# A change to a kernel

A Trainium2 kernel in raw Bass. Each change is traced through the code before it is run; then its result is given, and at the end why.

## The inputs

From the reference program:

~~~python
kernel_name = 'mk_perceiver_d1_seqx_r4_c18f9a'
~~~

The reference program's inputs, by name, type and shape:

~~~text
x: float32 [32, 64, 256]
ctx_1024: float32 [32, 1601, 256]
L0_xattn_W_Q: float32 [256, 256]
L0_xattn_b_Q: float32 [256]
L0_xattn_W_K: float32 [256, 256]
L0_xattn_b_K: float32 [256]
L0_xattn_W_V: float32 [256, 256]
L0_xattn_b_V: float32 [256]
L0_xattn_W_O: float32 [256, 256]
L0_xattn_b_O: float32 [256]
L0_attn_Win: float32 [256, 1024]
L0_attn_bin: float32 [1024]
L0_attn_Wx: float32 [512, 48]
L0_attn_bx: float32 [48]
L0_attn_Wdt: float32 [16, 512]
L0_attn_bdt: float32 [512]
L0_attn_A_log: float32 [512, 16]
L0_attn_Dp: float32 [512]
L0_attn_Wout: float32 [512, 256]
L0_attn_bout: float32 [256]
L0_ffn_router_w: float32 [8, 256]
L0_ffn_router_b: float32 [8]
L0_ffn_w1: float32 [8, 1024, 256]
L0_ffn_b1: float32 [8, 1024]
L0_ffn_w2: float32 [8, 256, 1024]
L0_ffn_b2: float32 [8, 256]
~~~

## The kernel

This version passes the check below. Parts that the changes do not touch are left out, as marked.

~~~python
import concourse.bass as bass
from concourse import mybir
from contextlib import ExitStack
F32 = mybir.dt.float32
F32R = mybir.dt.float32r
ACT = mybir.ActivationFunctionType
ALU = mybir.AluOpType
AX = mybir.AxisListType.X
P = 128
BATCH, LATENTS, DIM = 32, 64, 256
KEYS = 1601
TOK = BATCH * LATENTS
TT = TOK // P
KD = DIM // P
HEADS, HD = 16, 16
HPM = P // HD
GROUPS, HPG = HEADS // 4, 4
SIDE = HPG * HD
GCOLS = HPG * LATENTS
def side(g):
    return slice((g % 2) * SIDE, (g % 2 + 1) * SIDE)
def place(pair):
    g = pair // 2
    return (g % 2) * 4 + (g // 2) * 2 + pair % 2
def column(h):
    g = h // HPG
    return (g % 2) * BANK + (g // 2) * GCOLS + (h % HPG) * LATENTS
BANK = 512
EPS = 1e-5
INNER, STATE, RANK = 512, 16, 16
# ... lines 31 to 38 stand in the diff
class Names:
    pass
def even(n):
    return n + n % 2
def column_tiles(v):
    return v.rearrange("(m p) -> p m", p=P)
LN_GROUPS = TOK // BANK
GT = TT // LN_GROUPS
def nothing(engine, g):
    pass
def normalize_and_transpose(nc, tag, x_tok, xn, xn_T, ident, sp_start=None, pool_start=None,
                            pe_before=nothing, act_before=nothing, dve_before=nothing, pe_after=nothing):
    with ExitStack() as ctx:
        TURNED = 3
        stats = ctx.enter_context(nc.sbuf_tensor(f"{tag}_stats", [P, TT, 6], F32))
        mean_var = ctx.enter_context(nc.sbuf_tensor(f"{tag}_mean_var", [P, TT, 2], F32))
        rstd = ctx.enter_context(nc.sbuf_tensor(f"{tag}_rstd", [P, TT], F32))
        banks = [ctx.enter_context(nc.psum_tensor(f"{tag}_T{i}", [P, BANK], F32)) for i in range(TURNED)]
# ... lines 57 to 96 left out
        def _(pe):
# ... lines 98 to 107 left out
            def after(g):
# ... lines 109 to 111 left out
            for g in range(LN_GROUPS + 1):
# ... lines 113 to 116 left out
                if g > 1:
                    after(g - 2)
            after(LN_GROUPS - 1)
        @block.scalar
        def _(act):
# ... lines 122 to 124 left out
            def copy(g):
                for k in range(KD):
                    n = g * KD + k
                    act.wait_ge(transposed, n + 1)
                    nc.scalar.copy(xn_T[:, k, g * BANK:(g + 1) * BANK], banks[n % TURNED][:, :]).then_inc(copied, 1)
            for g in range(LN_GROUPS):
                act_before(act, g)
                root(g)
                if g >= 1:
                    copy(g - 1)
            copy(LN_GROUPS - 1)
# ... lines 136 to 150 left out
def project_queries(nc, d, s, xn_T):
    with ExitStack() as ctx:
        wq = ctx.enter_context(nc.sbuf_tensor("wq", [P, KD, DIM], F32))
        wk = ctx.enter_context(nc.sbuf_tensor("wk", [P, KD, DIM], F32))
        wv = ctx.enter_context(nc.sbuf_tensor("wv", [P, KD, DIM], F32))
        bq = ctx.enter_context(nc.sbuf_tensor("bq", [P, KD], F32))
        tile_mask = ctx.enter_context(nc.sbuf_tensor("tile_mask", [P, HPM], F32))
        banks = [ctx.enter_context(nc.psum_tensor(f"q_bank{i}", [P, BANK], F32)) for i in range(4)]
        loaded = ctx.enter_context(nc.semaphore("q_loaded"))
        mask_made = ctx.enter_context(nc.semaphore("mask_made"))
        hi_made = ctx.enter_context(nc.semaphore("weights_hi_made"))
        projected = ctx.enter_context(nc.semaphore("q_projected"))
        copied = ctx.enter_context(nc.semaphore("q_copied"))
        block = ctx.enter_context(nc.Block())
        @block.sync
        def _(sp):
            for dst, src in ((wq, d.W_Q), (wk, d.W_K), (wv, d.W_V)):
                sp.dma_start(dst[:, :, :], src.rearrange("(k p) n -> p k n", p=P)).then_inc(loaded, 16)
            sp.dma_start(bq[:, :], column_tiles(d.b_Q), allow_slow_non_contiguous=True).then_inc(loaded, 16)
            sp.dma_start(s.bk[:, :], column_tiles(d.b_K), allow_slow_non_contiguous=True).then_inc(loaded, 16)
        @block.gpsimd
        def _(pool):
            nc.gpsimd.memset(s.one[:, :], 1.0)
            nc.gpsimd.memset(tile_mask[:, :], 1.0).then_inc(mask_made, 1)
            pool.wait_ge(mask_made, 1)
            nc.gpsimd.affine_select(out=tile_mask[:, :], in_=tile_mask[:, :], compare_op=ALU.is_ge,
                                    fill=0.0, base=0, pattern=[[-HD, HPM]], channel_multiplier=1) \
                .then_inc(mask_made, 1)
            pool.wait_ge(mask_made, 2)
            nc.gpsimd.affine_select(out=tile_mask[:, :], in_=tile_mask[:, :], compare_op=ALU.is_ge,
                                    fill=0.0, base=HD - 1, pattern=[[HD, HPM]], channel_multiplier=-1) \
                .then_inc(mask_made, 1)
            pool.wait_ge(mask_made, 3)
            nc.gpsimd.tensor_tensor(s.head_mask[:, :], tile_mask[:, 0:HPG], tile_mask[:, HPG:HPM], ALU.add) \
                .then_inc(mask_made, 1)
        @block.vector
        def _(dve):
            dve.wait_ge(loaded, 80)
            nc.vector.tensor_copy(s.wk_hi[:, :, :], wk[:, :, :]).then_inc(hi_made, 1)
            nc.vector.tensor_copy(s.wv_hi[:, :, :], wv[:, :, :]).then_inc(hi_made, 1)
# ... lines 191 to 194 left out
            for v in s.values:
                nc.vector.memset(v[:, :, :, HD:VW], 1.0)
        @block.tensor
        def _(pe):
            pe.wait_ge(loaded, 80)
            n = 0
            for m in range(KD):
                for c in range(TOK // BANK):
                    if n >= 4:
                        pe.wait_ge(copied, n - 3)
                    for k in range(KD):
                        last = nc.tensor.matmul(banks[n % 4][:, :], wq[:, k, m * P:(m + 1) * P],
                                                xn_T[:, k, c * BANK:(c + 1) * BANK],
                                                start=(k == 0), stop=(k == KD - 1))
                    last.then_inc(projected, 1)
                    n += 1
        @block.scalar
        def _(act):
            n = 0
            for m in range(KD):
                for c in range(TOK // BANK):
                    act.wait_ge(projected, n + 1)
                    nc.scalar.activation(s.queries[:, m, c * BANK:(c + 1) * BANK], banks[n % 4][:, :],
                                         ACT.Identity, bias=bq[:, m:m + 1]).then_inc(copied, 1)
                    n += 1
# ... lines 220 to 255 stand in the diff
def attention(nc, d, s, batches=BATCH):
    with ExitStack() as ctx:
        def sb(name, shape, dt=F32):
            return ctx.enter_context(nc.sbuf_tensor(name, shape, dt))
        def sem(name):
            return ctx.enter_context(nc.semaphore(name))
        ctx_hi = [sb(f"ctx_hi{c}", [P, KD, even(size)], F32R) for c, (_, size) in enumerate(CHUNKS)]
        ctx_lo = [sb(f"ctx_lo{c}", [P, KD, even(size)], F32R) for c, (_, size) in enumerate(CHUNKS)]
        keys_lo = [sb(f"keys_lo{i}", [P, KD, KEYS_EVEN], F32R) for i in range(2)]
        keys_hi = [sb(f"keys_hi{i}", [P, KD, KEYS_EVEN], F32R) for i in range(2)]
        q_part = sb("q_part", [P, KD, LATENTS])
        q_part_hi = sb("q_part_hi", [P, KD, LATENTS], F32R)
        q_part_lo = sb("q_part_lo", [P, KD, LATENTS], F32R)
        q_lo = [sb(f"q_lo{i}", [P, KD, GCOLS], F32R) for i in range(2)]
        q_hi = [sb(f"q_hi{i}", [P, KD, GCOLS], F32R) for i in range(2)]
        max_part = [sb(f"max_part{i}", [P, HEADS // 2, len(CHUNKS)]) for i in range(2)]
        neg_max = sb("neg_max", [P, P])
        own_pair = sb("own_pair", [P, 4])
        shifts = sb("shifts", [P, BANK], F32R)
        ones = sb("ones_row", [P, P], F32R)
        probs = [sb(f"probs{i}", [P, HEADS * LATENTS]) for i in range(2)]
        mixed = [sb(f"mixed{i}", [P, 4 * LATENTS]) for i in range(2)]
        work = [ctx.enter_context(nc.psum_tensor(f"work{i}", [P, BANK], F32)) for i in range(WORK_BANKS)]
        scores = [ctx.enter_context(nc.psum_tensor(f"scores{i}", [P, KD * BANK], F32)) for i in range(2)]
        acc = ctx.enter_context(nc.psum_tensor("acc", [P, BANK], F32))
        ctx_loaded = [sem(f"ctx_loaded{i}") for i in range(2)]
        hi_split = sem("hi_split")
        lo_split = sem("lo_split")
        unit_done = sem("unit_done")
        unit_evacuated = sem("unit_evacuated")
        unit_copied = sem("unit_copied")
        keys_hi_made = sem("keys_hi_made")
        maxima_done = sem("maxima_done")
        q_parted = sem("q_parted")
        q_masked = sem("q_masked")
        scores_ready = sem("scores_ready")
        shift_made = sem("shift_made")
        exp_done = sem("exp_done")
        probs_used = sem("probs_used")
        acc_copied = sem("acc_copied")
# ... lines 296 to 302 stand in the diff
            engine.wait_ge(unit_copied if copied else unit_evacuated, b * len(of_engine) + of_engine.index(u) + 1)
        @block.sync
        def _(sp):
            def load(b):
                for c, (start, size) in enumerate(CHUNKS):
                    g = b * NC + c
                    if not isinstance(b, int) or g >= 2:
                        sp.wait_ge(lo_split, g - 1)
# ... lines 311 to 318 stand in the diff
            def mask_queries(b, par, tokens):
                if not isinstance(b, int) or b >= 1:
                    pool.wait_ge(probs_used, (b - 1) * NT + CREDIT)
                    pool.wait_ge(q_masked, b * 2)
                one = s.one[:, :].rearrange("p (a b) -> p a b", a=1).to_broadcast([P, KD, LATENTS])
                nc.gpsimd.tensor_tensor(q_part[:, :, :], tokens, one, ALU.mult)
                nc.gpsimd.tensor_tensor(q_part_hi[:, :, :], tokens, one, ALU.mult).then_inc(q_parted, 1)
                pool.wait_ge(q_parted, b * 2 + 1)
                nc.gpsimd.tensor_tensor(q_part_lo[:, :, :], q_part[:, :, :], q_part_hi[:, :, :].bitcast(F32), ALU.subtract) \
                    .then_inc(q_parted, 1)
                pool.wait_ge(q_parted, b * 2 + 2)
                shape = [P, KD, HPG, LATENTS]
                for part, masked in ((q_part_hi, q_hi), (q_part_lo, q_lo)):
                    nc.gpsimd.tensor_tensor(
                        masked[par][:, :, :].rearrange("p m (h l) -> p m h l", h=HPG),
                        part[:, :, :].bitcast(F32).rearrange("p m (a l) -> p m a l", a=1).to_broadcast(shape),
                        s.head_mask[:, :].rearrange("p (b h a) -> p b h a", b=1, a=1).to_broadcast(shape), ALU.mult) \
                        .then_inc(q_masked, 1)
            def split(b, c):
                n = even(CHUNKS[c][1])
                pool.wait_ge(hi_split, b * NC + c + 1)
                nc.gpsimd.tensor_tensor(ctx_lo[c][:, :, 0:n], s.ctx_whole[c % 2][:, :, 0:n],
                                        ctx_hi[c][:, :, 0:n].bitcast(F32), ALU.subtract).then_inc(lo_split, 1)
            def prepare(b, par, more=True):
                pool.wait_ge(lo_split, (b + 1) * NC)
                mask_queries(b, par, s.queries[:, :, bass.ds(b * LATENTS, LATENTS)])
                if more:
                    for c in range(NC):
                        split(b + 1, c)
# ... lines 348 to 358 stand in the diff
                n = even(CHUNKS[c][1])
                dve.wait_ge(ctx_loaded[c % 2], (b * (NC // 2) + c // 2 + 1) * 16)
                if not isinstance(b, int) or b >= 1:
                    dve.wait_ge(unit_done, (b - 1) * NU + LAST_OF_CHUNK[c] + 1)
                nc.vector.tensor_copy(ctx_hi[c][:, :, 0:n], s.ctx_whole[c % 2][:, :, 0:n]) \
                    .then_inc(hi_split, 1)
            def unit(b, par, u):
                bank = work[u % WORK_BANKS]
                if UNITS[u][0] == "k":
                    dve.wait_ge(keys_hi_made, b * len(K_UNITS) + K_UNITS.index(u) + 1)
                else:
                    dve.wait_ge(unit_done, b * NU + u + 1)
                if UNITS[u][0] == "k":
                    _, m, c = UNITS[u]
                    start, n = CHUNKS[c][0], even(CHUNKS[c][1])
                    nc.vector.scalar_tensor_tensor(keys_lo[par][:, m, start:start + n], bank[:, 0:n], s.bk[:, m:m + 1],
                                                   keys_hi[par][:, m, start:start + n].bitcast(F32),
                                                   ALU.add, ALU.subtract).then_inc(unit_evacuated, 1)
                elif UNITS[u][0] == "max":
                    _, pair, c = UNITS[u]
                    nc.vector.reduce_max(max_part[par][:, place(pair), c:c + 1], bank[:, 0:CHUNKS[c][1]], AX) \
                        .then_inc(unit_evacuated, 1)
                    if u == LAST_MAX:
                        wait_evacuated(dve, b, u)
                        nc.vector.tensor_reduce(
                            neg_max[:, :].rearrange("p (h x) -> p h x", h=2)[:, :, 0:4],
                            max_part[par][:, :, :].rearrange("p (h x) c -> p h x c", h=2), AX, ALU.max, negate=True) \
                            .then_inc(maxima_done, 1)
                else:
                    shape = [P, 4, P]
                    nc.vector.tensor_tensor(
                        shifts[:, :].rearrange("p (x q) -> p x q", x=4),
                        bank[:, 0:P].rearrange("p (a q) -> p a q", a=1).to_broadcast(shape),
                        own_pair[:, :].rearrange("p (x a) -> p x a", a=1).to_broadcast(shape), ALU.mult) \
                        .then_inc(unit_evacuated, 1)
            def prepare(b, par, more=True):
                for u in range(NU):
                    if UNITS[u][0] not in COPIED_KINDS:
                        unit(b, par, u)
                    if more and u in LAST_OF_CHUNK:
                        split(b + 1, LAST_OF_CHUNK.index(u))
            nc.vector.memset(acc[:, :], 0.0)
            nc.vector.memset(neg_max[:, :], 0.0)
            nc.vector.tensor_tensor(own_pair[:, :], s.ident[:, 0:4], s.ident[:, SIDE:SIDE + 4], ALU.add)
            nc.vector.tensor_copy(ones[:, :], s.one[:, 0:1].to_broadcast([P, P])).then_inc(shift_made, 1)
            dve.wait_ge(shift_made, 1)
# ... lines 405 to 415 stand in the diff
                bank = work[u % WORK_BANKS]
                if UNITS[u][0] == "k":
                    _, m, c = UNITS[u]
                    start, n = CHUNKS[c][0], even(CHUNKS[c][1])
                    act.wait_ge(unit_done, b * NU + u + 1)
# ... lines 421 to 433 stand in the diff
                    n = b * NT + t
                    slot = (par * NT + t) % 2
                    rows = TILES[t][1]
                    act.wait_ge(scores_ready, n + 1)
                    act.wait_ge(probs_used, n + 1)
# ... lines 439 to 445 stand in the diff
                nc.scalar.copy(mixed[par][:, :], acc[:, par * DIM:(par + 1) * DIM]).then_inc(acc_copied, 1)
                act.wait_ge(acc_copied, b + 1 + CREDIT)
                act.dma_start(d.mixed[bass.ds(b, 1), :, :].rearrange("a p n -> p a n"),
                              mixed[par][:, :].rearrange("p (a n) -> p a n", a=1)).then_inc(mixed_stored[par], 16)
            act.sem_inc(exp_done, CREDIT)
            act.sem_inc(acc_copied, CREDIT)
            for par in range(2):
# ... lines 453 to 464 stand in the diff
        def _(pe):
            def unit(b, par, u):
                if UNITS[u] is None:
                    return
                kind = UNITS[u][0]
                bank = work[u % WORK_BANKS]
                if not isinstance(b, int) or b * NU + u - WORK_BANKS >= 0:
                    if u >= WORK_BANKS:
                        wait_evacuated(pe, b, u - WORK_BANKS)
                    else:
                        wait_evacuated(pe, b - 1, min(u + len(UNITS) - WORK_BANKS, NU - 1))
                if kind == "k":
                    _, m, c = UNITS[u]
                    n = even(CHUNKS[c][1])
                    if m == 0:
                        pe.wait_ge(lo_split, b * NC + c + 1)
                    cols = slice(m * P, (m + 1) * P)
                    parts = [(w, x, k) for w, x in ((s.wk_hi, ctx_hi), (s.wk_hi, ctx_lo), (s.wk_lo, ctx_hi))
                             for k in range(KD)]
                    for i, (w, x, k) in enumerate(parts):
# ... lines 485 to 493 stand in the diff
                                 for x, w in ((ctx_hi, s.wv_hi), (ctx_hi, s.wv_lo), (ctx_lo, s.wv_hi))]
                        for n, (x, w, k) in enumerate(parts):
                            last = nc.tensor.matmul(bank[0:rows, i * DIM:(i + 1) * DIM],
                                                    x[c][:, k, at:at + rows], w[:, k, :],
                                                    start=(n == 0), stop=(n == len(parts) - 1))
                elif kind == "max":
                    _, pair, c = UNITS[u]
                    start, size = CHUNKS[c]
                    g, at = pair // 2, (pair % 2) * P
                    if pair == PAIRS[0]:
                        pe.wait_ge(q_masked, b * 2 + 2)
                        wait_evacuated(pe, b, UNITS.index(("k", KD - 1, c)))
                    last = nc.tensor.matmul(bank[:, 0:even(size)], q_hi[par][side(g), g // 2, at:at + P],
                                            keys_hi[par][side(g), g // 2, start:start + even(size)],
                                            start=True, stop=True)
                else:
                    pe.wait_ge(maxima_done, b + 1)
                    last = nc.tensor.matmul(bank[:, 0:P], neg_max[:, :], s.ident[:, :], start=True, stop=True)
                last.then_inc(unit_done, 1)
            def score(b, par, t):
                start, rows = TILES[t]
                bank = scores[(par * NT + t) % 2]
                pe.wait_ge(exp_done, b * NT + t + 1)
# ... lines 517 to 519 left out
                for m in range(KD):
                    for n, (k, q) in enumerate(parts):
                        for g in (2 * m, 2 * m + 1):
                            at = column(g * HPG)
                            last = nc.tensor.matmul(bank[0:rows, at:at + GCOLS], k[par][side(g), m, start:start + rows],
# ... lines 525 to 528 left out
                for h in range(2):
                    last = nc.tensor.matmul(bank[0:rows, h * BANK:(h + 1) * BANK], ones[side(h), 0:rows],
                                            shifts[side(h), :], start=False, stop=True, skip_group_check=True)
                last.then_inc(scores_ready, 1)
            def mix(b, par, t):
                rows = TILES[t][1]
                pe.wait_ge(exp_done, b * NT + t + 1 + CREDIT)
                if t == 0:
                    pe.wait_ge(acc_copied, b + 1)
                    wait_evacuated(pe, b, max(u for u in range(NU) if UNITS[u][0] == "v"))
                p = probs[(par * NT + t) % 2]
                for g in range(GROUPS):
                    for j in range(4):
                        h = 4 * g + j
                        last = nc.tensor.matmul(
                            acc[32 * j:32 * j + VW, par * DIM + g * LATENTS:par * DIM + (g + 1) * LATENTS],
                            s.values[par][0:rows, t, h, :], p[0:rows, column(h):column(h) + LATENTS],
                            start=(t == 0 and g == 0), stop=(t == NT - 1), skip_group_check=True)
# ... lines 547 to 556 stand in the diff
                    score(b + 1, 1 - par, 0)
            pe.sem_inc(probs_used, CREDIT)
# ... lines 559 to 570 stand in the diff
    s = Names()
    s.queries, s.head_mask, s.bk = sb("queries", [P, KD, TOK]), sb("head_mask", [P, HPG]), sb("bk", [P, KD])
# ... lines 573 to 579 stand in the diff
    with ExitStack() as ctx:
        def sb(name, shape, dt=F32):
            return ctx.enter_context(nc.sbuf_tensor(name, shape, dt))
        def sem(name):
            return ctx.enter_context(nc.semaphore(name))
        G = HEADS // 4
        SPREAD_RING, OUTS_RING = 2, 3
        PAIR = P // LATENTS
        CB = BANK // LATENTS
        CT = BANK // P
        mixed = sb("mixed_b", [P, BATCH, G, LATENTS])
        mixed_T = sb("mixed_T", [P, G, TOK])
        row_of = sb("row_of", [P, P, 32])
        inverse = sb("inverse", [P, G * LATENTS])
        wo = sb("wo", [P, G, DIM])
        bv = sb("bv", [P, G])
        bo = sb("bo", [P, DIM])
        spread = [ctx.enter_context(nc.psum_tensor(f"o_spread{i}", [P, PAIR, G * LATENTS], F32)) for i in range(SPREAD_RING)]
        outs = [ctx.enter_context(nc.psum_tensor(f"o_outs{i}", [P, BANK], F32)) for i in range(OUTS_RING)]
        loaded, cleared, sums_loaded = sem("o_loaded"), sem("o_cleared"), sem("o_sums_loaded")
        mixed_loaded = [sem(f"mixed_loaded{c}") for c in range(TOK // BANK)]
# ... lines 601 to 604 left out
        NCH = TOK // BANK
        def sp_start(sp):
            sp.dma_start(inverse[:, :], d.mixed.rearrange("b (j i) n -> b j i n", i=32)[:, :, HD, :]
                         .rearrange("b j n -> (b j) n")).then_inc(sums_loaded, 16)
            for c in range(NCH):
                batches = slice(c * CB, (c + 1) * CB)
                sp.dma_start(mixed[:, batches, :, :].rearrange("p b g l -> p b (g l)"),
                             d.mixed.rearrange("b p n -> p b n")[:, batches, :]).then_inc(mixed_loaded[c], 16)
            load_ssm_weights(sp, d, s)
        def add_values_bias(act, c):
            act.wait_ge(divided, CT * (c + 1))
            for g in range(G):
                part = mixed_T[:, g, c * BANK:(c + 1) * BANK]
                nc.scalar.activation(part, part, ACT.Identity, bias=bv[:, g:g + 1]).then_inc(biased, 1)
        def act_start(act):
            act.dma_start(bo[:, :], d.b_O.rearrange("(a n) -> a n", a=1).to_broadcast([P, DIM])).then_inc(loaded, 16)
            act.wait_ge(cleared, 2)
            for j in range(4):
                rows = slice(32 * j, 32 * j + HD)
                act.dma_start(wo[rows, :, :], d.W_O.rearrange("(g c e) n -> c e g n", c=4, e=HD)[j]) \
                    .then_inc(loaded, 16)
                act.dma_start(bv[rows, :], d.b_V.rearrange("(g c e) -> c e g", c=4, e=HD)[j],
# ... lines 627 to 634 left out
        def pool_start(pool):
# ... lines 636 to 644 left out
            nc.gpsimd.tensor_tensor(s.x_tok[:, :, :], s.x_tok[:, :, :],
                                    bo[:, :].rearrange("p (a n) -> p a n", a=1).to_broadcast([P, TT, DIM]), ALU.add) \
# ... lines 647 to 657 left out
        def project(pe, c):
            pe.wait_ge(biased, G * (c + 1))
            for t in range(CT * c, CT * (c + 1)):
                if t >= OUTS_RING:
                    pe.wait_ge(added, t + 1 - OUTS_RING)
                for g in range(G):
                    last = nc.tensor.matmul(outs[t % OUTS_RING][:, 0:DIM], mixed_T[:, g, t * P:(t + 1) * P], wo[:, g, :],
# ... lines 665 to 684 left out
        def dve_before(dve, c):
# ... lines 686 to 692 left out
            for t in range(CT * c, CT * (c + 1)):
                dve.wait_ge(projected, t + 1)
                nc.vector.tensor_tensor(s.x_tok[:, t, :], s.x_tok[:, t, :], outs[t % OUTS_RING][:, 0:DIM], ALU.add) \
# ... lines 696 to 701 left out
NCH = TOK // BANK
def ssm_weights(nc, ctx, s):
    def sb(name, shape):
        return ctx.enter_context(nc.sbuf_tensor(name, shape, F32))
# ... lines 706 to 728 left out
def ssm_projections(nc, d, s, xn_T):
    with ExitStack() as ctx:
        def sb(name, shape, dt=F32):
            return ctx.enter_context(nc.sbuf_tensor(name, shape, dt))
# ... lines 733 to 738 left out
        z = [sb(f"z{i}", [P, BANK]) for i in range(ZRING)]
        log = [sb(f"log{i}", [P, BANK]) for i in range(RING)]
        lost = [sb(f"lost{i}", [P, BANK]) for i in range(RING)]
        banks = [ctx.enter_context(nc.psum_tensor(f"s_bank{i}", [P, BANK], F32)) for i in range(BANKS)]
# ... lines 743 to 750 left out
        def piece(n):
            m, c = divmod(n, NCH)
            return m, slice(c * BANK, (c + 1) * BANK)
# ... lines 754 to 781 left out
        def _(pe):
            def bank(n):
# ... lines 784 to 793 left out
            def from_tokens(n, m, cols):
                out = bank(n)
# ... lines 796 to 801 left out
            for c in range(NCH):
                cols = slice(c * BANK, (c + 1) * BANK)
                out = bank(XP + c)
# ... lines 805 to 809 left out
            for n in range(PIECES):
                m, cols = piece(n)
                out = bank(DT + n)
# ... lines 813 to 819 left out
        def _(act):
# ... lines 821 to 825 left out
            for c in range(NCH):
                act.wait_ge(filled, XP + c + 1)
                nc.scalar.activation(xp[:, c * BANK:(c + 1) * BANK], banks[(XP + c) % BANKS][0:BC_COLS, :],
# ... lines 829 to 882 left out
def ssm_scan(nc, d, s):
    with ExitStack() as ctx:
        def sb(name, shape, dt=F32):
            return ctx.enter_context(nc.sbuf_tensor(name, shape, dt))
# ... lines 887 to 906 left out
        def each_state(engine, half, body):
# ... lines 908 to 910 left out
            with engine.Fori(0, (STATE - 4) // 2) as i:
# ... lines 912 to 916 left out
        def _(sp):
            sp.dma_start(s.wout[:, :, :], d.Wout.rearrange("(k p) n -> p k n", p=P)).then_inc(wout_loaded, 16)
            sp.dma_start(s.bout[:, :], d.bout.rearrange("(a n) -> a n", a=1).to_broadcast([P, DIM])) \
                .then_inc(wout_loaded, 16)
            for half in range(HALVES):
                cols = slice(half * HALF, (half + 1) * HALF)
                def load(n, par, r):
                    for i, (dst, used, loaded) in enumerate(((b_all, dbx_done, b_loaded), (c_all, hc_done, c_loaded))):
                        at_least(sp, used, r - KI)
                        sp.dma_start(dst[par][:, :], d.bc[i, bass.ds(n, 1), cols].to_broadcast([P, HALF])) \
                            .then_inc(loaded[par], 16)
                each_state(sp, half, load)
# ... lines 929 to 994 left out
        def _(pe):
            pe.wait_ge(skip_made, KI)
            for half in range(HALVES):
                def start_sums():
                    for k in range(KI):
                        if half > 0:
                            pe.wait_ge(y_done, (half - 1) * KI + k + 1)
                        for c in range(HALF // BANK):
                            at = half * HALF + c * BANK
                            nc.tensor.matmul(y[k][:, c * BANK:(c + 1) * BANK], skip[:, k, :], s.xs[:, k, at:at + BANK],
                                             start=True, stop=False)
                def add_up(n, par, r):
                    for k in range(KI):
                        pe.wait_ge(hc_done, r + k + 1)
                        for c in range(HALF // BANK):
                            cols = slice(c * BANK, (c + 1) * BANK)
# ... lines 1011 to 1022 left out
def ssm_output(nc, d, s, xn, xn_T, logits_bank):
    with ExitStack() as ctx:
        RING = 3
        banks = [ctx.enter_context(nc.psum_tensor(f"out_bank{i}", [P, BANK], F32)) for i in range(RING)]
# ... lines 1027 to 1037 left out
        def pe_before(pe, g):
            for t in range(g * GT, (g + 1) * GT):
                if t >= RING:
                    pe.wait_ge(added, t + 1 - RING)
                for k in range(KI):
                    last = nc.tensor.matmul(banks[t % RING][:, 0:DIM], s.y[:, k, t * P:(t + 1) * P], s.wout[:, k, :],
# ... lines 1044 to 1051 left out
        def dve_before(dve, g):
            for t in range(g * GT, (g + 1) * GT):
                dve.wait_ge(bias_added, t + 1)
                dve.wait_ge(projected, t + 1)
                nc.vector.tensor_tensor(s.x_tok[:, t, :], s.x_tok[:, t, :], banks[t % RING][:, 0:DIM], ALU.add) \
# ... lines 1057 to 1061 left out
BLOCKS = (2 * TOK + EXPERTS * (SLOTS - 1)) // SLOTS
ST = SLOTS // P
# ... lines 1064 to 1066 left out
def route(nc, d, s, xn, logits_bank):
    with ExitStack() as ctx:
        def sb(name, shape, dt=F32):
            return ctx.enter_context(nc.sbuf_tensor(name, shape, dt))
        def sem(name):
            return ctx.enter_context(nc.semaphore(name))
        E = EXPERTS
        zeros = sb("zeros", [P, DIM])
# ... lines 1075 to 1083 left out
        before = sb("before", [P, TT, E, E])
# ... lines 1085 to 1110 left out
        read = sb("read", [P, SLOT_TILES])
# ... lines 1112 to 1126 left out
        def _(sp):
            sp.dma_start(rb[:, :], d.router_b.rearrange("(a e) -> a e", a=1).to_broadcast([P, E])).then_inc(loaded, 16)
            for i in range(2):
                sp.dma_start(d.rows[0:2 * TOK, :].rearrange("(t i p) n -> p t i n", p=P, i=2)[:, :, i, :], xn[:, :, :]) \
                    .then_inc(rows_stored, 16)
            sp.wait_ge(zeros_made, 1)
            sp.dma_start(d.rows[2 * TOK:2 * TOK + P, :], zeros[:, :]).then_inc(rows_stored, 16)
            sp.dma_start(s.b1_all[:, :, :], d.b1_T.rearrange("e p k -> p e k")).then_inc(s.biases_loaded, 16)
            sp.dma_start(s.b2_all[:, :, :], d.b2.rearrange("(a e) n -> a e n", a=1).to_broadcast([P, EXPERTS, DIM])) \
# ... lines 1136 to 1183 left out
        def _(dve):
# ... lines 1185 to 1204 left out
            nc.vector.tensor_tensor(before[:, :, :, :], across(L, tee), over(L, tee), ALU.is_gt)
# ... lines 1206 to 1208 left out
            then(nc.vector.tensor_tensor(before[:, :, :, :], before[:, :, :, :], same[:, :, :, :], ALU.add))
            then(nc.vector.tensor_reduce(place[:, :, :], before[:, :, :, :], AX, ALU.add))
# ... lines 1211 to 1238 left out
            for i, (away, pick) in enumerate(((FAR, ALU.min), (-FAR, ALU.max))):
# ... lines 1240 to 1277 left out
def experts(nc, d, s):
    with ExitStack() as ctx:
        def sb(name, shape, dt=F32):
            return ctx.enter_context(nc.sbuf_tensor(name, shape, dt))
# ... lines 1282 to 1288 left out
        w2_hi = [sb(f"w2_hi{i}", [P, KF, DIM], F32R) for i in range(2)]
        w2_lo = [sb(f"w2_lo{i}", [P, KF, DIM], F32R) for i in range(2)]
        b1 = [sb(f"b1_{i}", [P, KF]) for i in range(2)]
        rows = [sb(f"rows{i}", [P, ST, DIM]) for i in range(2)]
# ... lines 1293 to 1296 left out
        y = [sb(f"y_out{i}", [P, ST, DIM]) for i in range(2)]
        up = [ctx.enter_context(nc.psum_tensor(f"up{i}", [P, BANK], F32)) for i in range(QUARTERS)]
        turned = ctx.enter_context(nc.psum_tensor("turned", [P, BANK], F32))
        down = [ctx.enter_context(nc.psum_tensor(f"down{i}", [P, BANK], F32)) for i in range(ST)]
# ... lines 1301 to 1313 left out
        def each_block(engine, body):
            pairs = (BLOCKS - 5) // 2
            body(0, 0, True)
            body(1, 1, True)
            with engine.Fori(0, pairs) as i:
                body(i * 2 + 2, 0, True)
                body(i * 2 + 3, 1, True)
            for j in range(2 * pairs + 2, BLOCKS):
                body(j, j % 2, j + 1 < BLOCKS)
        @block.sync
        def _(sp):
            def load(j, par, more):
                if isinstance(j, int) and j == 0:
                    return
                at_least(sp, w1_split, j - 1)
                at_least(sp, w2_split, j - 1)
                load_weights(sp, d, s, j, par)
            each_block(sp, load)
# ... lines 1332 to 1334 left out
        def _(pool):
            def gather(j, par):
                for t in range(ST):
                    nc.gpsimd.indirect_dma_start(rows[par][:, t, :], None, d.rows,
# ... lines 1339 to 1348 left out
            def beside(j, par, more):
# ... lines 1350 to 1353 left out
                if more:
# ... lines 1355 to 1369 left out
        def _(dve):
            def prepare(j, par, part):
                if part == 0:
                    dve.wait_ge(w_loaded[par], (j - par) * 16 + 32)
                    at_least(dve, down_done, (j - 1) * ST)
                    nc.vector.tensor_copy(w1_hi[par][:, :, :], w1[par]).then_inc(w1_hi_done, 1)
                elif part == 1:
                    nc.vector.tensor_copy(w2_hi[par][:, :, :], w2[par]).then_inc(w2_hi_done, 1)
                    e = dve.value_load(s.block_expert[0:1, bass.ds(j, 1)], min_val=0, max_val=EXPERTS - 1)
                    nc.vector.tensor_copy(b1[par][:, :], b1_all[:, bass.ds(e, 1), :].rearrange("p a k -> p (a k)")) \
                        .then_inc(b1_chosen, 1)
                elif part == 2:
                    dve.wait_ge(w2_hi_done, j + 1)
                    nc.vector.tensor_tensor(w2_lo[par][:, :, :], w2[par], w2_hi[par][:, :, :].bitcast(F32),
                                            ALU.subtract).then_inc(w2_split, 1)
                else:
                    dve.wait_ge(x_hi_done, j + 1)
                    nc.vector.tensor_tensor(x_lo[par][:, :, :], turned[:, :].rearrange("p (k n) -> p k n", k=KD),
                                            x_hi[par][:, :, :].bitcast(F32), ALU.subtract).then_inc(x_split, 1)
            def choose_rows_in(j, par):
                nc.vector.tensor_copy(rows_in[par][:, :], s.row_in[:, bass.ds(j * ST, ST)]).then_inc(rows_in_chosen, 1)
            def compute(j, par, more):
                if is_block(j + 2):
                    choose_rows_in(j + 2, par)
                for q in range(QUARTERS):
# ... lines 1395 to 1400 left out
                    if more:
                        prepare(j + 1, 1 - par, q)
# ... lines 1403 to 1405 left out
                for t in range(ST):
                    dve.wait_ge(down_done, j * ST + t + 1)
                    nc.vector.tensor_tensor(y[par][:, t:t + 1, :], down[t][:, 0:DIM].rearrange("p (a n) -> p a n", a=1),
# ... lines 1409 to 1412 left out
            for part in range(4):
                prepare(0, 0, part)
            each_block(dve, compute)
        @block.scalar
        def _(act):
            def rows_hi(j, par):
                act.wait_ge(rows_turned, j + 1)
                nc.scalar.copy(x_hi[par][:, :, :], turned[:, :].rearrange("p (k n) -> p k n", k=KD)).then_inc(x_hi_done, 1)
            def compute(j, par, more):
# ... lines 1422 to 1428 left out
                if more:
# ... lines 1430 to 1433 left out
        def _(pe):
            def turn(j, par):
                pe.wait_ge(rows_loaded[par], (j - par) * (8 * ST) + 16 * ST)
                at_least(pe, x_split, j)
                for k in range(KD):
                    for t in range(ST):
                        last = nc.tensor.transpose(turned[:, (k * ST + t) * P:(k * ST + t + 1) * P],
                                                   rows[par][:, t, k * P:(k + 1) * P], s.ident[:, :])
                last.then_inc(rows_turned, 1)
            def compute(j, par, more):
                pe.wait_ge(w1_split, j + 1)
                pe.wait_ge(x_split, j + 1)
                for f in range(KF):
# ... lines 1447 to 1452 left out
                    for n, (w, x, k) in enumerate(parts):
# ... lines 1454 to 1457 left out
                if more:
# ... lines 1459 to 1461 left out
                for f in range(KF):
# ... lines 1463 to 1465 left out
                    for t in range(ST):
                        for n, (h, w) in enumerate(((h_hi, w2_hi), (h_hi, w2_lo), (h_lo, w2_hi))):
                            last = nc.tensor.matmul(down[t][:, 0:DIM], h[:, f, t * P:(t + 1) * P], w[par][:, f, :],
# ... lines 1469 to 1473 left out
def combine(nc, d, s):
    with ExitStack() as ctx:
        fetched = [ctx.enter_context(nc.sbuf_tensor(f"fetched{g}", [P, GT, 2, DIM], F32)) for g in range(LN_GROUPS)]
# ... lines 1477 to 1482 left out
        def _(sp):
# ... lines 1484 to 1487 left out
            for g in range(LN_GROUPS):
                sp.wait_ge(added, 2 * GT * (g + 1))
                sp.dma_start(d.out[g * BANK:(g + 1) * BANK, :].rearrange("(t p) n -> p t n", p=P),
# ... lines 1491 to 1504 left out
def perceiver(nc, d):
    with ExitStack() as ctx:
        def sb(name, shape, dt=F32):
            return ctx.enter_context(nc.sbuf_tensor(name, shape, dt))
        x_tok, ident = sb("x_tok", [P, TT, DIM]), sb("ident", [P, P])
        with ExitStack() as inner:
# ... lines 1511 to 1513 left out
            with ExitStack() as first:
                xn_T = first.enter_context(nc.sbuf_tensor("xn_T1", [P, KD, TOK], F32))
                xn = first.enter_context(nc.sbuf_tensor("xn1", [P, TT, DIM], F32))
# ... lines 1517 to 1521 left out
        xn = sb("xn", [P, TT, DIM])
# ... lines 1523 to 1525 left out
        with ExitStack() as inner:
# ... lines 1527 to 1532 left out
            with ExitStack() as scanned:
# ... lines 1534 to 1540 left out
                s.bout = s.win[:, 1, 0:DIM]
# ... lines 1542 to 1548 left out
            s.b2_all = inner.enter_context(nc.sbuf_tensor("b2_all", [P, EXPERTS, DIM], F32))
# ... lines 1550 to 1554 left out
def laid_out(inputs):
# ... lines 1556 to 1561 left out
    arrays["x"] = np.asarray(inputs["x"]).reshape(TOK, DIM)
# ... lines 1563 to 1568 left out
def build(nc, shapes):
    def array(name):
        return nc.dram_tensor(f"in_{name}", shapes[name], F32, kind="ExternalInput").ap()
# ... lines 1572 to 1580 left out
    d.mixed = nc.dram_tensor("scratch_mixed", (BATCH, P, DIM), F32).ap()
    d.z = nc.dram_tensor("scratch_z", (KI, P, TOK), F32).ap()
    d.bc = nc.dram_tensor("scratch_bc", (2, STATE, TOK), F32).ap()
    d.rows = nc.dram_tensor("scratch_rows", (2 * TOK + P, DIM), F32).ap()
    d.results = nc.dram_tensor("scratch_results", (2 * TOK + BLOCKS * SLOTS, DIM), F32).ap()
    d.out = nc.dram_tensor("out", (TOK, DIM), F32, kind="ExternalOutput").ap()
    perceiver(nc, d)
def kernel(**inputs):
# ... lines 1589 to 1594 left out
    return r.results[0]["out"].reshape(BATCH, LATENTS, DIM)
~~~

## The check

Each version is built for the chip and then run in the instruction-level simulator with its race detector on. The run must end, and the outputs must be finite and agree with the reference within bounds. A version can fail by a data race, a semaphore race, a deadlock, NaN or inf, wrong values, a read of memory that it has not written, or a refusal by the build. The simulator fills memory that was never written with NaN and refuses most reads of bytes that still belong to an earlier tile. The race detector takes semaphore waits and drains, with what follows from them, as order. Queue order serves between TensorE's matmuls and transposes, except in the row-tile case below; on another engine it does not order a compute instruction's write after an earlier compute instruction's read, whatever the distance. It also counts as data races, when nothing orders them, two engines on one PSUM bank and 32-partition quadrant, reads included; two matmuls from different row tiles of one tiling mode into one bank and quadrant; and two Pool instructions in which different Q7 cores both read or both write the same 16 partitions, the cores being counted from each operand's start partition. A wait on an engine's compute instruction covers its earlier compute instructions. Most reads of SBUF or PSUM bytes last written under another tensor's name are refused, padding included.

## Change 1, to the kernel above

~~~diff
--- before.py
+++ after.py
@@ -31,8 +31,10 @@
 KI = INNER // P
 EXPERTS, FF = 8, 1024
 KF = FF // P
-CHUNKS = [(0, 512), (512, 512), (1024, 512), (1536, KEYS - 1536)]
 TILES = [(s, min(P, KEYS - s)) for s in range(0, KEYS, P)]
+CHUNK_TILES = [[0, 1, 2], [3, 4, 5], [6, 7, 8], [9, 10, 11, 12]]
+CHUNKS = [(tiles[0] * P, min(KEYS, (tiles[-1] + 1) * P) - tiles[0] * P) for tiles in CHUNK_TILES]
+LONGEST = 450
 NT = len(TILES)
 KEYS_EVEN = KEYS + KEYS % 2
 VW = HD + 1
@@ -220,36 +222,40 @@
 PAIRS = [0, 2, 1, 3, 4, 6, 5, 7]
 def keys_unit(m, c):
     return [("k", m, c)]
-def values_unit(j):
-    return [("v", j)]
+def values_unit(*tiles):
+    return [("v", tiles)]
 def maxima(c, first, last):
     return [("max", pair, c) for pair in PAIRS[first:last]]
 BESIDE_TILES = [
-    keys_unit(0, 0),
-    keys_unit(1, 0),
-    maxima(0, 0, 2) + keys_unit(0, 1),
-    maxima(0, 2, 4) + keys_unit(1, 1),
-    maxima(0, 4, 6) + keys_unit(0, 2),
-    maxima(0, 6, 8) + keys_unit(1, 2),
-    maxima(1, 0, 3) + keys_unit(0, 3) + keys_unit(1, 3) + values_unit(0),
-    maxima(1, 3, 6) + values_unit(1),
-    maxima(1, 6, 8) + maxima(2, 0, 1) + values_unit(2),
-    maxima(2, 1, 4) + values_unit(3),
-    maxima(2, 4, 7) + values_unit(4),
-    maxima(2, 7, 8) + maxima(3, 0, 8) + values_unit(5),
-    values_unit(6) + [("row",)],
+    ([], keys_unit(0, 0)),
+    ([], keys_unit(1, 0) + values_unit(2)),
+    ([], maxima(0, 0, 2) + keys_unit(0, 1)),
+    ([], maxima(0, 2, 4) + keys_unit(1, 1) + values_unit(5)),
+    ([], maxima(0, 4, 6) + keys_unit(0, 2)),
+    ([], maxima(0, 6, 8) + keys_unit(1, 2) + values_unit(8)),
+    (maxima(1, 0, 2), maxima(1, 2, 4) + keys_unit(0, 3)),
+    (maxima(1, 4, 6), maxima(1, 6, 8) + keys_unit(1, 3)),
+    (maxima(2, 0, 2), maxima(2, 2, 4) + values_unit(0, 1)),
+    (maxima(2, 4, 6), maxima(2, 6, 8) + values_unit(3, 4)),
+    (maxima(3, 0, 2), maxima(3, 2, 4) + values_unit(6, 7)),
+    (maxima(3, 4, 6), maxima(3, 6, 8) + values_unit(9, 10)),
+    ([], [("row",)] + values_unit(11, 12)),
 ]
-UNITS = [unit for tile in BESIDE_TILES for unit in tile]
+UNITS = [unit for before, after in BESIDE_TILES for unit in before + after]
 NU = len(UNITS)
 ROW = UNITS.index(("row",))
 LAST_MAX = max(u for u in range(NU) if UNITS[u][0] == "max")
 WORK_BANKS = 3
 UNITS += [None] * (-NU % WORK_BANKS)
-BESIDE = [[u for u in range(NU) if sum(len(x) for x in BESIDE_TILES[:t]) <= u < sum(len(x) for x in BESIDE_TILES[:t + 1])]
-          for t in range(NT)]
+BESIDE = []
+for before, after in BESIDE_TILES:
+    start = sum(len(units) for places in BESIDE for units in places)
+    BESIDE.append([list(range(start, start + len(before))),
+                   list(range(start + len(before), start + len(before) + len(after)))])
 K_UNITS = [u for u in range(NU) if UNITS[u][0] == "k"]
-LAST_OF_CHUNK = [max(u for u in range(NU) if UNITS[u][0] == "v" and UNITS[u][1] // 2 == c)
-                 for c in range(len(CHUNKS))]
+CHUNK_OF = {t: c for c, tiles in enumerate(CHUNK_TILES) for t in tiles}
+LAST_OF_CHUNK = [max(u for u in range(NU) if (UNITS[u][0] == "v" and CHUNK_OF[UNITS[u][1][0]] == c)
+                     or (UNITS[u][0] == "k" and UNITS[u][2] == c)) for c in range(len(CHUNKS))]
 COPIED_KINDS = ("v",)
 CREDIT = 2
 STORE_CREDIT = 16
@@ -296,7 +302,6 @@
         mixed_stored = [sem(f"mixed_stored{i}") for i in range(2)]
         block = ctx.enter_context(nc.Block())
         NC = len(CHUNKS)
-        pairs = (batches - 1) // 2
         def wait_evacuated(engine, b, u):
             copied = UNITS[u][0] in COPIED_KINDS
             of_engine = [i for i in range(NU) if (UNITS[i][0] in COPIED_KINDS) == copied]
@@ -311,8 +316,7 @@
                     sp.dma_start(s.ctx_whole[c % 2][:, :, 0:size],
                                  d.ctx_T[bass.ds(b, 1), :, start:start + size]
                                  .rearrange("a (k p) s -> p (a k) s", p=P)).then_inc(ctx_loaded[c % 2], 16)
-            load(0)
-            with sp.Fori(1, batches) as b:
+            for b in range(batches):
                 load(b)
         @block.gpsimd
         def _(pool):
@@ -348,11 +352,8 @@
             for c in range(NC):
                 split(0, c)
             prepare(0, 0)
-            if pairs:
-                with pool.Fori(0, pairs) as i:
-                    prepare(i * 2 + 1, 1)
-                    prepare(i * 2 + 2, 0)
-            prepare(batches - 1, 1, more=False)
+            for b in range(1, batches):
+                prepare(b, b % 2, more=b + 1 < batches)
         @block.vector
         def _(dve):
             def split(b, c):
@@ -405,11 +406,8 @@
             for c in range(NC):
                 split(0, c)
             prepare(0, 0)
-            if pairs:
-                with dve.Fori(0, pairs) as i:
-                    prepare(i * 2 + 1, 1)
-                    prepare(i * 2 + 2, 0)
-            prepare(batches - 1, 1, more=False)
+            for b in range(1, batches):
+                prepare(b, b % 2, more=b + 1 < batches)
         @block.scalar
         def _(act):
             def unit(b, par, u):
@@ -421,13 +419,14 @@
                     nc.scalar.activation(keys_hi[par][:, m, start:start + n], bank[:, 0:n],
                                          ACT.Identity, bias=s.bk[:, m:m + 1]).then_inc(keys_hi_made, 1)
                 elif UNITS[u][0] == "v":
-                    j = UNITS[u][1]
-                    tiles = min(2, NT - 2 * j)
-                    rows = TILES[2 * j][1]
+                    tiles = UNITS[u][1]
+                    bank_tiles = bank[:, 0:len(tiles) * DIM].rearrange("p (t h e) -> p t h e", t=len(tiles), h=HEADS)
+                    rows = min(TILES[t][1] for t in tiles)
                     act.wait_ge(unit_done, b * NU + u + 1)
-                    nc.scalar.copy(
-                        s.values[par][0:rows, 2 * j:2 * j + tiles, :, 0:HD],
-                        bank[0:rows, 0:tiles * DIM].rearrange("p (t h e) -> p t h e", t=tiles, h=HEADS)) \
+                    if rows < P:
+                        nc.scalar.copy(s.values[par][:, tiles[0], :, 0:HD], bank_tiles[:, 0, :, :])
+                        tiles, bank_tiles = tiles[1:], bank_tiles[:, 1:]
+                    nc.scalar.copy(s.values[par][0:rows, tiles[0]:tiles[0] + len(tiles), :, 0:HD], bank_tiles[0:rows]) \
                         .then_inc(unit_copied, 1)
             def attend(b, par, ahead):
                 for t in range(NT):
@@ -439,7 +438,7 @@
                     nc.scalar.activation(probs[slot][0:rows, :], scores[slot][0:rows, :], ACT.Exp,
                                          scale=1.0 / HD ** 0.5).then_inc(exp_done, 1)
                     if ahead:
-                        for u in BESIDE[t]:
+                        for u in BESIDE[t][0] + BESIDE[t][1]:
                             unit(b + 1, 1 - par, u)
                 act.wait_ge(probs_used, b * NT + NT + CREDIT)
                 act.wait_ge(mixed_stored[par], (b - par) * 8 + STORE_CREDIT)
@@ -453,12 +452,8 @@
                 act.sem_inc(mixed_stored[par], STORE_CREDIT)
             for u in range(NU):
                 unit(0, 0, u)
-            if pairs:
-                with act.Fori(0, pairs) as i:
-                    attend(i * 2, 0, True)
-                    attend(i * 2 + 1, 1, True)
-            attend(batches - 2, 0, True)
-            attend(batches - 1, 1, False)
+            for b in range(batches):
+                attend(b, b % 2, b + 1 < batches)
             for par in range(2):
                 act.wait_ge(mixed_stored[par], 16 * (batches // 2) + STORE_CREDIT)
         @block.tensor
@@ -485,9 +480,8 @@
                         last = nc.tensor.matmul(bank[:, 0:n], w[:, k, cols], x[c][:, k, 0:n],
                                                 start=(i == 0), stop=(i == len(parts) - 1))
                 elif kind == "v":
-                    j = UNITS[u][1]
-                    c = j // 2
-                    for i, t in enumerate(range(2 * j, min(2 * j + 2, NT))):
+                    c = CHUNK_OF[UNITS[u][1][0]]
+                    for i, t in enumerate(UNITS[u][1]):
                         start, rows = TILES[t]
                         at = start - CHUNKS[c][0]
                         parts = [(x, w, k) for k in range(KD)
@@ -547,10 +541,13 @@
                 last.then_inc(probs_used, 1)
             def attend(b, par, ahead):
                 for t in range(NT):
+                    if ahead:
+                        for u in BESIDE[t][0]:
+                            unit(b + 1, 1 - par, u)
                     if t + 1 < NT:
                         score(b, par, t + 1)
                     if ahead:
-                        for u in BESIDE[t]:
+                        for u in BESIDE[t][1]:
                             unit(b + 1, 1 - par, u)
                     mix(b, par, t)
                 if ahead:
@@ -559,12 +556,8 @@
             for u in range(NU):
                 unit(0, 0, u)
             score(0, 0, 0)
-            if pairs:
-                with pe.Fori(0, pairs) as i:
-                    attend(i * 2, 0, True)
-                    attend(i * 2 + 1, 1, True)
-            attend(batches - 2, 0, True)
-            attend(batches - 1, 1, False)
+            for b in range(batches):
+                attend(b, b % 2, b + 1 < batches)
 def attention_memory(nc, ctx):
     def sb(name, shape, dt=F32):
         return ctx.enter_context(nc.sbuf_tensor(name, shape, dt))
@@ -573,7 +566,7 @@
     s.one = sb("one", [P, 1])
     s.wk_hi, s.wk_lo = sb("wk_hi", [P, KD, DIM], F32R), sb("wk_lo", [P, KD, DIM], F32R)
     s.wv_hi, s.wv_lo = sb("wv_hi", [P, KD, DIM], F32R), sb("wv_lo", [P, KD, DIM], F32R)
-    s.ctx_whole = [sb(f"ctx_whole{i}", [P, KD, BANK]) for i in range(2)]
+    s.ctx_whole = [sb(f"ctx_whole{i}", [P, KD, LONGEST]) for i in range(2)]
     s.values = [sb(f"values{i}", [P, NT, HEADS, VW]) for i in range(2)]
     return s
 def attention_output(nc, d, s, xn, xn_T):
~~~

### Trace

1. Hunks in order.
 - Constants: `CHUNKS` is regrouped by `CHUNK_TILES`, and `LONGEST = 450` is new.
 - Units: `values_unit` takes tile tuples, `BESIDE_TILES` is split into before and after lists, and `UNITS`, `BESIDE`, `CHUNK_OF` and `LAST_OF_CHUNK` follow.
 - `pairs` is removed.
 - The sync, Pool, DVE, ACT and PE loops are unrolled in Python instead of `Fori`.
 - ACT "v" evacuation uses one or two copies into `s.values`, with one `unit_copied` increment.
 - ACT runs both lists after the exponential.
 - PE "v" matmuls follow the tile tuple, and PE `attend` runs `BESIDE[t][0]` before `score`.
 - `s.ctx_whole` shrinks from `[P, KD, 512]` to `[P, KD, 450]`.

2. Chunk numbers. Tiles 0..12 start at multiples of 128, and tile 12 is (1536, 65). The chunks become (0, 384), (384, 384), (768, 384) and (1152, 449). `even` gives 384, 384, 384 and 450. The `ctx_hi` widths total 1602, as before (3·512+66), so SBUF does not grow. A key unit writes at most 450 fp32 columns, inside a 512-column bank. The last key slice ends at 1152+450 = 1602 = `KEYS_EVEN`. Bounds hold.

3. Unit numbers. There are 8 "k", 32 "max", 8 "v" and 1 "row", so NU = 49, padded to 51. The last four are 45 and 46 (max), 47 (row) and 48 (v 11, 12). `LAST_OF_CHUNK` picks v(0,1), v(3,4), v(6,7) and v(11,12), which come later than every key unit of their chunk and than the single-tile v units.

4. Does the work-bank wrap still protect the banks? For the next batch `min(u + 48, 48)` gives 48 for u = 0, 1 and 2, a "v" unit counted on `unit_copied`. Bank 0's last user is 48, which is right. Bank 1's last user is 46, a max. PE waits `maxima_done` before row 47, and DVE makes that increment after `wait_evacuated(dve, b, u)` for 46. Bank 2's last user is row 47, read by DVE into `shifts`. The wait on 48's ACT copy does not by itself cover that DVE read. `score` also reads `shifts`, and its lines 517 to 519, where a wait on `ROW` could stand, are left out. This place stays open rather than found faulty.

5. Is the two-copy evacuation complete? For v(11,12), `rows = min(128, 65) = 65`. The first copy takes tile 11 in full, and `tiles` becomes (12,). The second copy takes `bank_tiles[0:65]`, exactly the rows that the matmuls into `bank[0:rows, i*DIM:(i+1)*DIM]` wrote. Only the second increments, and a wait on an engine's compute instruction covers its earlier compute instructions. The two value groups in one bank run one after the other, so the second group's `start` clears only the bits of a finished sum. The Trainium skill's PSUM page says that bits, not data, are cleared.

6. Does moving max units ahead of `score(b, par, t + 1)` close a cycle? At t = 6, PE first issues two c = 1 maxima. Their banks need units three places back, among them v(8) and k(1,2) from t = 5. ACT runs these after exponential 5, and the scores for tile 5 were issued at PE's t = 4. ACT's `probs_used` wait for tile 5 needs only mix 3, because of the credit of 2. PE's mix 5 waits for exponential 5, which is also reachable. At t = 8 the c = 2 maxima need k(1,2), done at t = 5. At t = 10 the c = 3 maxima need k(1,3), from t = 7. No cycle appears.

7. Are `values[1 - par]` overwritten too early, since v(2) is now copied at t = 1? ACT ends each batch with `act.wait_ge(probs_used, b * NT + NT + CREDIT)`, so all mixes of batch b−1 are over before attend(b) evacuates units for b+1.

8. Do the unrolled bounds match? Pool and DVE: `prepare(0)`, then b = 1..31 with `more` false at 31. ACT and PE: b = 0..31 with `ahead` false at 31. Sync loads 0..31. A middle trip, b = 15, has par 1 and prepares par 0. `b * NU + u - WORK_BANKS >= 0` with an integer b skips the wait only for b = 0, u < 3. Counts agree.

9. Who writes every column that a split reads? The load writes `s.ctx_whole[c % 2][:, :, 0:size]` with the unrounded size. DVE `split` reads `s.ctx_whole[c % 2][:, :, 0:n]` with `n = even(...)`. For c = 3, size is 449 and n is 450, so column 449 of `ctx_whole[1]` is read in both KD rows.

10. Run batch 0. Buffer 1 gets chunk 1 (columns 0..383), then chunk 3 (columns 0..448). No load into it ever reaches column 449, in any batch, since its other chunk is 384 wide. In the kernel before the change, chunk 3 had 65 columns and read 66, and chunk 1 had filled columns 0..511 of the same buffer. Column 65 therefore held older but finite data under the same name. The regrouping takes that cover away.

11. Does another line fill column 449? `attention_memory` only allocates. The Pool block of `project_queries` writes `s.one`, `tile_mask` and `s.head_mask`. The start of attention's DVE block writes `acc`, `neg_max`, `own_pair` and `ones`, then goes straight to `split(0, c)`. Pool and ACT in attention clear nothing of `ctx_whole`. Lines 191 to 194 are left out; they stand where the low parts of the weights are expected, and no printed line of the kernel needs a clear of `ctx_whole`. No printed write reaches the column.

12. Consequence. DVE's `split(0, 3)` waits for `ctx_loaded[1]` at 32 and then runs a `tensor_copy` of 450 columns. The last column was never written under this name, so the simulator meets NaN or bytes of an earlier tensor. Pool's subtraction reads the same column again. The result column, key 1601, is not used by maxima (`0:CHUNKS[c][1]`) or by the 65-row score, so wrong values would not follow, but the read itself breaks the rule.

13. Weighing. The read of column 449 is certain on every schedule and occurs in the first batch's preparation. The open bank 2 question of step 4 could matter only in a later batch and rests on unseen lines. The forecast is a refused read of unwritten padding, with hidden lines filling that column as the main chance of being wrong.

Verdict before the run: it reads memory that it has not written, or goes out of bounds (chance of passing: 10 in 100).

### Result

The version read memory that it had not written, or went out of bounds.

~~~text
RuntimeError: Attempt to read data for sbuf tensor ctx_whole1 (id: 17) accessed memory that's partially uninitialized
~~~

## Trying a fix

Steps 9 to 12 found this fault: the message's `ctx_whole1` is `s.ctx_whole[1]`, where chunk 3 loads 449 columns and `split` reads 450. A repair that keeps this read must give column 449 finite data under that name before the attention block starts; `project_queries` already sets up `s.values` there.

~~~diff
--- before.py
+++ after.py
@@ -197,4 +197,7 @@
             for v in s.values:
                 nc.vector.memset(v[:, :, :, HD:VW], 1.0)
+            for c, (_, size) in enumerate(CHUNKS):
+                if size % 2:
+                    nc.vector.memset(s.ctx_whole[c % 2][:, :, size:size + 1], 0.0)
         @block.tensor
         def _(pe):
~~~

The memset fills column 449 in both KD rows, and no load writes it afterwards, so every `split` reads zero there. It stands beside the `s.values` memsets, whose results attention already uses across the block's end, and adds no space or semaphore count. The main risk is a hidden second fault: bank 2, last read by DVE for the row unit, is likely covered by a wait in `score`'s left-out lines. The traced order of units shows no cycle. Chance of passing: 85 in 100.

The patched version passed the check.

The run confirms that defining column 449 is enough, in the simulator and not on a chip. The patch cures the fault: the padding is really written, and it gives up nothing of the change. "every `split` reads zero there" is too wide: only the splits of chunk 3 read that column. The bank 2 cover was a guess at left-out lines; the pass fits it. No other printed chunk has an odd size. "before the attention block starts" is stricter than the rule: a write of the column that is ordered before `split(0, 3)` reads it is enough.

## Why change 1 failed

The rule is the one stated under the check: most reads of memory that was never written are refused, padding included. A load by exact size and a read by `even(size)` differ by one column when the size is odd. Before the change that column was covered only by the longer chunk that had used the same buffer earlier.

By the code only the checker objects. The padding reaches only key column 1601. Maxima reduce `0:CHUNKS[c][1]`, the last score tile takes keys 1536..1600, and the last tile's value matmuls take local columns 384..448. No version was run on a chip.

The trace in hindsight. The forecast was right; steps 9 and 10 decided it.

Step 3 is false in "45 and 46 (max)": 45 is the last max, and 46 is v(9, 10).

Step 4 is false in "Bank 1's last user is 46, a max" and in "`wait_evacuated(dve, b, u)` for 46": 46 is a "v" unit, covered by the `unit_copied` wait on 48, and that DVE wait is for 45.

Step 6 is false in naming v(8) for the two early maxima: they are units 17 and 18 and need 14 (max) and 15, k(1, 2). v(8) is unit 16, needed by 19.

The message agrees with step 11's reading that lines 191 to 194 do not fill the column. Step 4's bank 2 doubt rests on unseen lines; the patched version has the same units and passed.

To carry over. When a change regroups chunks that are loaded by exact size but read at a rounded-up size, check for each buffer that some write still reaches the padding column before its first read; a longer chunk sharing the buffer may have been the only one that did.
